# A change to a kernel

A Trainium2 kernel in raw Bass. Each change is traced through the code before it is run; then its result is given, and at the end why.

## The inputs

From the reference program:

~~~python
kernel_name = 'mk_prb_d1_jaxref_r8_723c67'
~~~

The reference program's inputs, by name, type and shape:

~~~text
L0_attn_x: float32 [8, 512, 128]
L0_attn_ln_g: float32 [128]
L0_attn_ln_b: float32 [128]
L0_attn_w_qkv: float32 [128, 384]
L0_attn_b_qkv: float32 [384]
L0_attn_w_rel: float32 [8, 16]
L0_attn_w_out: float32 [128, 128]
L0_attn_b_out: float32 [128]
L0_ffn_W_r: float32 [128, 128]
L0_ffn_W_k: float32 [128, 128]
L0_ffn_W_v: float32 [128, 128]
L0_ffn_mu_r: float32 [128]
L0_ffn_mu_k: float32 [128]
~~~

## The kernel

This version passes the check below.

~~~python
from contextlib import ExitStack
import numpy as np
import concourse.bass as bass
from concourse import mybir
B, T, C, H, HD = 8, 512, 128, 16, 8
P = 128
TB = T // P
G = H // 4
STEPS = G * TB
LEAD = 6
HALF = 64
H2 = H // 2
Q_PARTS = (0, 1, 0)
K_PARTS = (0, 0, 1)
NPROD = len(Q_PARTS)
KREL = NPROD * HD
KMAX = 2 * KREL
KROWS = KMAX + 2
SCORE_HEADS = (0, 2, 1, 3)
MAX_HEADS = (1, 3, 0, 2)
VW = 32
WARM_UP = 10
AV_AFTER = {"first": 2, "middle": 1, "last": 2}
RING = 16
EARLY = 4
EPS = 1e-5
SCALE = HD ** -0.5
W_Q, W_K, W_V, W_R, W_KF, W_VF, W_O = range(7)
C_G, C_B, C_BQ, C_BK, C_MUR, C_MUK = range(6)
PLAN = {
    0: [("xaT", "next"), None, None],
    1: [("q", "next"), None, None],
    2: [("k", "next"), ("m1", "this"), None],
    4: [("xnT", "next"), ("inv", "prev"), None],
    5: [None, ("o0", "end"), None],
    6: [("r", "next"), ("m2", "this"), None],
    8: [("kf", "next"), None, None],
    9: [("v", "next"), ("o1", "end"), None],
    10: [("out", "prev"), ("m3", "this"), None],
    12: [("kv", "next"), None, None],
    13: [("o2", "end"), None, None],
    14: [None, ("m0", "next"), None],
}
def plan(kind, unit, place):
    use = PLAN.get(unit, [None] * 3)[place]
    return None if use is None or use[1] in {"first": ("prev", "end"), "middle": ("end",), "last": ("next",)}[kind] else use
def bank(tile):
    return 1 if tile == 4 * STEPS - 1 else tile % 3
def since_bank(tile):
    back = 1
    while bank((tile - back) % (4 * STEPS)) != bank(tile):
        back += 1
    return back
def rows_of(head, count):
    first = HALF * (head % 2)
    return slice(first, first + count)
def build(nc, x, weights, cols, rows, rel_in, k_rel, ident, out, scratch, rel_scratch, o_scratch, inv_scratch):
    fp32, fp32r, i32 = mybir.dt.float32, mybir.dt.float32r, mybir.dt.int32
    ALU, ACT, AX = mybir.AluOpType, mybir.ActivationFunctionType, mybir.AxisListType
    ctx = ExitStack()
    with ctx:
        def sb(name, shape, dt=fp32):
            return ctx.enter_context(nc.sbuf_tensor(name, shape, dt))
        def sem(name):
            return ctx.enter_context(nc.semaphore(name))
        w_sb = sb("w_sb", [P, 7, C])
        c_sb = sb("c_sb", [P, 6])
        table_in = sb("table_in", [P, 1])
        mu_rest = sb("mu_rest", [P, 2])
        row_sb = sb("row_sb", [P, 2, C])
        idf = sb("idf", [P, P])
        rel_sb = sb("rel_sb", [2 * HD, P + T])
        kr_sb = sb("kr_sb", [KROWS - KREL, T])
        x_all = sb("x_all", [P, B, TB, C])
        stats = sb("stats", [P, B, TB, 6])
        moments = sb("moments", [P, B * TB, 2])
        lnw = sb("lnw", [P, 2, B * TB])
        lny = sb("lny", [P, 2, B * TB])
        lnt = sb("lnt", [P, 2, B * TB])
        x_less_mean = sb("x_less_mean", [P, TB, C])
        xn_tok = sb("xn_tok", [P, TB, C])
        xa_tok = sb("xa_tok", [P, TB, C])
        xnT = sb("xnT", [P, 1 + T])
        xaT = sb("xaT", [P, T])
        rel_full = sb("rel_full", [P, T])
        rel_parts = sb("rel_parts", [P, 2, T], fp32r)
        full = [sb(f"full_{n}", [P, T]) for n in "qk"]
        parts = [sb(f"parts_{n}", [P, 2, T], fp32r) for n in "qk"]
        Q = sb("Q", [P, H2, T], fp32r)
        K = sb("K", [P, H2, T], fp32r)
        negmax = sb("negmax", [P, 2, 16])
        nm_rows = sb("nm_rows", [16, 2, 2, P], fp32r)
        v_stage = sb("v_stage", [P, TB, C])
        V = sb("V", [P, TB, H, VW])
        probs = sb("probs", [P, RING, T])
        o_raw = sb("o_raw", [P, T])
        rsum = sb("rsum", [P, 2, TB, 4])
        sums = sb("sums", [P, T // HD])
        inv = sb("inv", [P, T // HD])
        oC = sb("oC", [P, T])
        invC = sb("invC", [P, T])
        o_n = sb("o_n", [P, TB, C])
        oT = sb("oT", [P, T])
        mix_a = sb("mix_a", [P, T])
        mix_b = sb("mix_b", [P, T])
        xrT = sb("xrT", [P, T])
        xkT = sb("xkT", [P, T])
        th = sb("th", [P, TB, C])
        gate = sb("gate", [P, TB, C])
        relu = sb("relu", [P, T])
        kact = sb("kact", [P, T])
        kv_sb = sb("kv_sb", [P, TB, C])
        ffn = sb("ffn", [P, TB, C])
        xb = sb("xb", [P, TB, C])
        res_next = sb("res_next", [P, TB, C])
        res = sb("res", [P, TB, C])
        y_sb = sb("y_sb", [P, TB, C])
        max_ps = ctx.enter_context(nc.psum_tensor("max_ps", [P, 3, T], fp32))
        sc_ps = ctx.enter_context(nc.psum_tensor("sc_ps", [P, 3, T], fp32))
        av_ps = ctx.enter_context(nc.psum_tensor("av_ps", [P, T], fp32))
        sh_ps = ctx.enter_context(nc.psum_tensor("sh_ps", [P, T], fp32))
        sh_tok = sh_ps[:, :].rearrange("p (j c) -> p j c", j=TB)
        sh_heads = sh_ps[:, :].rearrange("p (j h w) -> p j h w", j=TB, w=VW)
        sh_m = sh_ps[0:16, 0:P]
        def product_of(n, b):
            return sc_ps[:, 0, :] if n == 1 and isinstance(b, int) and b == 0 else sh_ps[:, :]
        x_first_loaded = sem("x_first_loaded")
        x_early_loaded = sem("x_early_loaded")
        x_late_loaded = sem("x_late_loaded")
        cols_loaded = sem("cols_loaded")
        qk_weights_loaded = sem("qk_weights_loaded")
        weights_loaded = sem("weights_loaded")
        rel_loaded = sem("rel_loaded")
        rows_loaded = sem("rows_loaded")
        ident_loaded = sem("ident_loaded")
        kr_loaded = sem("kr_loaded")
        krel_loaded = [sem(f"krel{n}_loaded") for n in range(2)]
        rel_written = sem("rel_written")
        qrel_loaded = [sem(f"qrel{n}_loaded") for n in range(2)]
        scratch_written = [sem(f"scratch_{n}_written") for n in "qk"]
        slab_loaded = [sem(f"slab{g}_loaded") for g in range(G)]
        m_loaded = [sem(f"m{g}_loaded") for g in range(G)]
        y_stored = sem("y_stored")
        max_tile = sem("max_tile")
        score_tile = sem("score_tile")
        av_step = sem("av_step")
        xnT_made = sem("xnT_made")
        xaT_made = sem("xaT_made")
        q_made = sem("q_made")
        k_made = sem("k_made")
        v_made = sem("v_made")
        r_made = sem("r_made")
        kf_made = sem("kf_made")
        kv_made = sem("kv_made")
        m_made = sem("m_made")
        o_made = sem("o_made")
        onT_made = sem("onT_made")
        out_made = sem("out_made")
        rows_maxed = sem("rows_maxed")
        probs_ready = sem("probs_ready")
        small_ready = sem("small_ready")
        zeros_ready = sem("zeros_ready")
        stats_ready = sem("stats_ready")
        ln_chain = sem("ln_chain")
        later_stats = sem("later_stats")
        newton_chain = sem("newton_chain")
        less_mean = sem("less_mean")
        xn_ready = sem("xn_ready")
        xa_ready = sem("xa_ready")
        xnT_ready = sem("xnT_ready")
        xaT_ready = sem("xaT_ready")
        full_ready = [sem(f"full_{n}_ready") for n in "qk"]
        high_ready = [sem(f"high_{n}_ready") for n in "qk"]
        parts_ready = [sem(f"parts_{n}_ready") for n in "qk"]
        rel_made = sem("rel_made")
        rel_full_ready = sem("rel_full_ready")
        rel_high_ready = sem("rel_high_ready")
        rel_parts_ready = sem("rel_parts_ready")
        m_high = sem("m_high")
        m_low = sem("m_low")
        v_staged = sem("v_staged")
        v_ready = sem("v_ready")
        mix_chain = sem("mix_chain")
        xr_ready = sem("xr_ready")
        xk_ready = sem("xk_ready")
        th_ready = sem("th_ready")
        relu_ready = sem("relu_ready")
        gate_ready = sem("gate_ready")
        kact_ready = sem("kact_ready")
        xb_ready = sem("xb_ready")
        kv_read = sem("kv_read")
        ffn_ready = sem("ffn_ready")
        res_next_ready = sem("res_next_ready")
        res_ready = sem("res_ready")
        o_raw_ready = sem("o_raw_ready")
        rsum_ready = sem("rsum_ready")
        o_written = sem("o_written")
        sums_loaded = sem("sums_loaded")
        inv_ready = sem("inv_ready")
        inv_written = sem("inv_written")
        o_loaded = sem("o_loaded")
        o_n_ready = sem("o_n_ready")
        oT_ready = sem("oT_ready")
        y_ready = sem("y_ready")
        waited = sem("waited")
        block = ctx.enter_context(nc.Block())
        def bodies(eng, body):
            body("first", 0)
            with eng.Fori(1, B - 1) as b:
                body("middle", b)
            body("last", B - 1)
        def chain(eng, sem_, base):
            done = [base]
            def link(ins):
                ins.then_inc(sem_, 1)
                done[0] = done[0] + 1
                eng.wait_ge(sem_, done[0])
            return link
        def positive(v):
            return not isinstance(v, int) or v > 0
        def slab_loads(b):
            return 64 * (b + 1)
        def by_head(tensor):
            return tensor.rearrange("(p h r) t -> p r h t", p=2, r=KREL)
        def load_rows(eng, operand, base, tensor, heads, signal):
            for p in range(2):
                first = HALF * p + base
                eng.dma_start(operand[first:first + KREL, heads, :].bitcast(fp32),
                              by_head(tensor)[p, :, heads]).then_inc(signal, 16)
        def write_part(eng, tensor, src, of, part, signal):
            slots = [a for a, which in enumerate(of) if which == part]
            step = slots[1] - slots[0] if len(slots) > 1 else 1
            rows_of_part = tensor.rearrange("(c a) t -> c a t", a=NPROD)[:, slots[0]:slots[-1] + 1:step, :]
            eng.dma_start(rows_of_part, src[:, part:part + 1, :].bitcast(fp32).to_broadcast([P, len(slots), T])).then_inc(signal, 16)
        def settle(eng):
            eng.sem_inc(waited, 1)
        @block.sync
        def _(sp):
            def write_scratch(n):
                for part in range(2):
                    write_part(sp, scratch[n], parts[n], (Q_PARTS, K_PARTS)[n], part, scratch_written[n])
            def load_slab(g):
                for n, operand in enumerate((Q, K)):
                    load_rows(sp, operand, 0, scratch[n], slice(2 * g, 2 * g + 2), slab_loaded[g])
            def load_m(g, b):
                after = (b - 1) * 4 * STEPS + 16 * (g + 1)
                if positive(after):
                    sp.wait_ge(score_tile, after)
                    settle(sp)
                for p, ready in enumerate((m_high, m_low)):
                    sp.wait_ge(ready, 4 * b + g + 1)
                    settle(sp)
                    sp.dma_start(Q[KMAX + p::HALF, 2 * g:2 * g + 2, :].bitcast(fp32),
                                 nm_rows[:, g % 2, p, :].bitcast(fp32)).then_inc(m_loaded[g], 16)
            def slab(g, b):
                after = (b - 1) * 4 * STEPS + 16 * (g + 1)
                if positive(after):
                    sp.wait_ge(score_tile, after)
                    settle(sp)
                load_slab(g)
            raw = o_scratch.rearrange("(h w) t -> h w t", w=VW)
            def write_o(g, b):
                sp.wait_ge(o_raw_ready, 4 * b + g + 1)
                settle(sp)
                if g == 0 and positive(b):
                    sp.wait_ge(o_loaded, 32 * b)
                    settle(sp)
                sp.dma_start(o_scratch[P * g:P * (g + 1)], o_raw[:, :]).then_inc(o_written, 16)
            def load_sums(b):
                sp.wait_ge(o_written, 64 * (b + 1))
                settle(sp)
                if positive(b):
                    sp.wait_ge(inv_ready, b)
                    settle(sp)
                sp.dma_start(sums[:, :], raw[:, HD, :].rearrange("h (e t) -> h e t", e=HD)).then_inc(sums_loaded, 16)
            def write_inv(b):
                sp.wait_ge(inv_ready, b + 1)
                settle(sp)
                if positive(b):
                    sp.wait_ge(o_loaded, 32 * b)
                    settle(sp)
                sp.dma_start(inv_scratch.rearrange("h (e t) -> (h e) t", e=HD), inv[:, :]).then_inc(inv_written, 16)
            def load_o(b):
                sp.wait_ge(inv_written, 16 * (b + 1))
                settle(sp)
                if positive(b):
                    sp.wait_ge(oT_ready, b)
                    settle(sp)
                sp.dma_start(oC[:, :], raw[:, 0:HD, :]).then_inc(o_loaded, 16)
                sp.dma_start(invC[:, :], inv_scratch[:, None, :].to_broadcast([H, HD, T])).then_inc(o_loaded, 16)
            def store(b):
                sp.wait_ge(y_ready, b + 1)
                settle(sp)
                sp.dma_start(out[bass.ds(b, 1)].rearrange("o (j p) c -> p (o j) c", p=P), y_sb[:, :, :]).then_inc(y_stored, 16)
            sp.dma_start(x_all[:, 0], x[0].rearrange("(j p) c -> p j c", p=P)).then_inc(x_first_loaded, 16)
            sp.dma_start(rel_sb[:, :], rel_in).then_inc(rel_loaded, 16)
            sp.dma_start(idf[:, :], ident).then_inc(ident_loaded, 16)
            sp.dma_start(kr_sb[:, :], k_rel).then_inc(kr_loaded, 16)
            sp.dma_start(w_sb[:, 0:W_V, :], weights[:, 0:W_V, :]).then_inc(qk_weights_loaded, 16)
            sp.dma_start(x_all[:, 1:EARLY], x[1:EARLY].rearrange("b (j p) c -> p b j c", p=P)).then_inc(x_early_loaded, 16)
            def load_krel(hs, signal):
                for p in range(2):
                    first = HALF * p + KREL
                    sp.dma_start(K[first:first + KROWS - KREL, hs, :].bitcast(fp32),
                                 kr_sb[:, None, :].to_broadcast([KROWS - KREL, hs.stop - hs.start, T])).then_inc(signal, 16)
            first, others = slice(0, 2), slice(2, H2)
            sp.wait_ge(kr_loaded, 16)
            load_krel(first, krel_loaded[0])
            sp.wait_ge(rel_high_ready, 1)
            write_part(sp, rel_scratch, rel_parts, Q_PARTS, 0, rel_written)
            sp.wait_ge(rel_parts_ready, 1)
            write_part(sp, rel_scratch, rel_parts, Q_PARTS, 1, rel_written)
            sp.wait_ge(high_ready[0], 1)
            write_part(sp, scratch[0], parts[0], Q_PARTS, 0, scratch_written[0])
            sp.wait_ge(parts_ready[0], 1)
            write_part(sp, scratch[0], parts[0], Q_PARTS, 1, scratch_written[0])
            sp.dma_start(w_sb[:, W_V:, :], weights[:, W_V:, :]).then_inc(weights_loaded, 16)
            sp.wait_ge(rel_written, 32)
            load_rows(sp, Q, KREL, rel_scratch, first, qrel_loaded[0])
            sp.wait_ge(scratch_written[0], 32)
            load_rows(sp, Q, 0, scratch[0], first, slab_loaded[0])
            sp.wait_ge(scratch_written[1], 32)
            load_slab(1)
            load_krel(others, krel_loaded[1])
            load_rows(sp, Q, KREL, rel_scratch, others, qrel_loaded[1])
            load_slab(2)
            load_slab(3)
            load_m(0, 0)
            def body(kind, b):
                if kind != "first":
                    write_o(3, b - 1)
                    load_sums(b - 1)
                if kind == "last":
                    load_m(1, b)
                    write_inv(b - 1)
                    load_o(b - 1)
                    load_m(2, b)
                    store(b - 1)
                    load_m(3, b)
                    return
                for g in range(G):
                    sp.wait_ge(slab_loaded[g], slab_loads(b))
                    settle(sp)
                sp.wait_ge(parts_ready[0], b + 2)
                settle(sp)
                write_scratch(0)
                load_m(1, b)
                sp.wait_ge(parts_ready[1], b + 2)
                settle(sp)
                write_scratch(1)
                for n in range(2):
                    sp.wait_ge(scratch_written[n], 32 * (b + 2))
                    settle(sp)
                slab(0, b + 1)
                if kind != "first":
                    write_inv(b - 1)
                    load_o(b - 1)
                write_o(0, b)
                load_m(2, b)
                slab(1, b + 1)
                write_o(1, b)
                if kind != "first":
                    store(b - 1)
                load_m(3, b)
                slab(2, b + 1)
                write_o(2, b)
                load_m(0, b + 1)
                slab(3, b + 1)
            bodies(sp, body)
            store(B - 1)
            sp.wait_ge(y_stored, 16 * B)
        @block.tensor
        def _(pe):
            last_use = []
            def take_bank(name, b):
                if last_use:
                    before, of = last_use
                    count = of + 1
                    if before[0] == "m":
                        done, count = m_low, 4 * of + int(before[1]) + 1
                    elif before[0] == "o" and before[1].isdigit():
                        done, count = o_n_ready, int(before[1]) + 1
                    elif before in ("q", "k"):
                        n = "qk".index(before)
                        done, count = (full_ready[n], of) if positive(of) else (parts_ready[n], 1)
                    else:
                        done = {"xnT": xnT_ready, "xaT": xaT_ready, "v": v_staged, "r": th_ready, "kf": relu_ready,
                                "kv": kv_read, "onT": oT_ready, "out": y_ready}[before]
                    pe.wait_ge(done, count)
                last_use[:] = name, b
            def transposes(src, made, ready=None, base=0):
                for j in range(TB):
                    if ready is not None:
                        pe.wait_ge(ready, base + j + 1)
                    last = nc.tensor.transpose(sh_ps[:, j * P:(j + 1) * P], src[:, j * P:(j + 1) * P], idf[:, :])
                last.then_inc(made, 1)
            def by_token(lhs, w, made):
                for j in range(TB):
                    last = nc.tensor.matmul(sh_ps[:, j * P:(j + 1) * P], lhs[:, j * P:(j + 1) * P],
                                            w_sb[:, w, :], start=True, stop=True)
                last.then_inc(made, 1)
            def by_channel(w, rhs, made):
                nc.tensor.matmul(sh_ps[:, :], w_sb[:, w, :], rhs[:, :], start=True, stop=True).then_inc(made, 1)
            flat = "p j c -> p (j c)"
            def use(name, b):
                if name == "inv":
                    return
                take_bank(name, b)
                if name == "xnT":
                    transposes(xn_tok[:, :, :].rearrange(flat), xnT_made, xn_ready, 4 * b)
                elif name == "xaT":
                    transposes(xa_tok[:, :, :].rearrange(flat), xaT_made, xa_ready, 4 * b)
                elif name == "q":
                    pe.wait_ge(xaT_ready, b + 1)
                    by_channel(W_Q, xaT, q_made)
                elif name == "k":
                    by_channel(W_K, xaT, k_made)
                elif name == "v":
                    by_token(xaT, W_V, v_made)
                elif name == "r":
                    pe.wait_ge(xr_ready, b + 1)
                    by_token(xrT, W_R, r_made)
                elif name == "kf":
                    pe.wait_ge(xk_ready, b + 1)
                    by_channel(W_KF, xkT, kf_made)
                elif name == "kv":
                    pe.wait_ge(kact_ready, b + 1)
                    by_token(kact, W_VF, kv_made)
                elif name[0] == "m":
                    g = int(name[1])
                    pe.wait_ge(rows_maxed, b * 4 * STEPS + 16 * (g + 1))
                    nc.tensor.transpose(sh_m, negmax[:, g % 2, :], idf[:, :]).then_inc(m_made, 1)
                elif name == "onT":
                    pe.wait_ge(o_n_ready, 4)
                    transposes(o_n[:, :, :].rearrange(flat), onT_made)
                elif name == "out":
                    pe.wait_ge(oT_ready, b + 1)
                    by_token(oT, W_O, out_made)
                else:
                    pe.wait_ge(o_raw_ready, 4 * b + int(name[1]) + 1)
                    transposes(o_raw, o_made)
            def max_tile_of(tile, b):
                g, i = tile // 16, tile % 16 // 4
                head = 4 * g + MAX_HEADS[tile % 4]
                n = b * 4 * STEPS + tile
                if tile % 16 == 0:
                    pe.wait_ge(slab_loaded[g], slab_loads(b))
                    if isinstance(b, int) and b == 0 and g < 2:
                        pe.wait_ge(krel_loaded[g], 32)
                        pe.wait_ge(qrel_loaded[g], 32)
                free = n - since_bank(tile) + 1
                if positive(free):
                    pe.wait_ge(rows_maxed, free)
                part = rows_of(head, KMAX)
                nc.tensor.matmul(max_ps[:, bank(tile), :], Q[part, head // 2, i * P:(i + 1) * P], K[part, head // 2, :],
                                 start=True, stop=True).then_inc(max_tile, 1)
            def score_tile_of(s, b, i):
                g, kt = s // 4, s % 4
                n = b * 4 * STEPS + 4 * s + i
                if kt == 0 and i == 0:
                    pe.wait_ge(m_loaded[g], 32 * (b + 1))
                free = n - since_bank(4 * s + i) + 1
                if positive(free):
                    pe.wait_ge(probs_ready, free)
                head = 4 * g + SCORE_HEADS[i]
                part = rows_of(head, KROWS)
                nc.tensor.matmul(sc_ps[:, bank(4 * s + i), :], K[part, head // 2, kt * P:(kt + 1) * P], Q[part, head // 2, :],
                                 start=True, stop=True).then_inc(score_tile, 1)
            def av(s, b):
                g, kt = s // 4, s % 4
                pe.wait_ge(probs_ready, b * 4 * STEPS + 4 * s + 4)
                if kt == 0:
                    pe.wait_ge(v_ready, 4 * b + g + 1)
                    if positive(4 * b + g):
                        pe.wait_ge(o_raw_ready, 4 * b + g)
                for i, hg in enumerate(SCORE_HEADS):
                    last = nc.tensor.matmul(av_ps[VW * hg:VW * (hg + 1), :], V[:, kt, 4 * g + hg, :],
                                            probs[:, (4 * s + i) % RING, :], start=kt == 0, stop=kt == TB - 1)
                last.then_inc(av_step, 1)
            def keep_warm(count):
                for _ in range(count):
                    nc.tensor.transpose(av_ps[:, 0:P], idf[:, :], idf[:, :])
            pe.wait_ge(rel_loaded, 16)
            nc.tensor.matmul(sc_ps[:, 1, :], rel_sb[:, 0:P], rel_sb[:, P:], start=True, stop=True).then_inc(rel_made, 1)
            pe.wait_ge(ident_loaded, 16)
            keep_warm(WARM_UP)
            use("xaT", 0)
            keep_warm(4)
            pe.wait_ge(qk_weights_loaded, 16)
            use("q", 0)
            nc.tensor.matmul(sc_ps[:, 0, :], w_sb[:, W_K, :], xaT[:, :], start=True, stop=True).then_inc(k_made, 1)
            use("xnT", 0)
            keep_warm(52)
            pe.wait_ge(parts_ready[1], 1)
            pe.wait_ge(rel_full_ready, 1)
            pe.wait_ge(weights_loaded, 16)
            between = {2: "v", 6: "r", 10: "kf", 16: "m0", 20: "kv"}
            for t in range(4 * LEAD):
                max_tile_of(t, 0)
                if t in between:
                    use(between[t], 0)
            def body(kind, b):
                of = {"prev": b - 1, "this": b, "next": b + 1, "end": b}
                last_use[:] = ("kv" if kind == "first" else "m0"), b
                for s in range(STEPS):
                    for i in range(4):
                        ahead = 4 * (s + LEAD) + i
                        if ahead < 4 * STEPS:
                            max_tile_of(ahead, b)
                        elif kind != "last":
                            max_tile_of(ahead - 4 * STEPS, b + 1)
                        score_tile_of(s, b, i)
                        if i == AV_AFTER[kind] and s > 0:
                            av(s - 1, b)
                        elif i == AV_AFTER[kind] and kind != "first":
                            av(STEPS - 1, b - 1)
                        if i < 3 and plan(kind, s, i) is not None:
                            name, whose = plan(kind, s, i)
                            use(name, of[whose])
            bodies(pe, body)
            av(STEPS - 1, B - 1)
            for name in ("o3", "onT", "out"):
                use(name, B - 1)
        @block.scalar
        def _(act):
            def exp_tile(s, b, i):
                n = b * 4 * STEPS + 4 * s + i
                if i == 0:
                    before = b * STEPS + s - RING // 4 + 1
                    if positive(before):
                        act.wait_ge(av_step, before)
                act.wait_ge(score_tile, n + 1)
                nc.scalar.activation(probs[:, (4 * s + i) % RING, :], sc_ps[:, bank(4 * s + i), :], ACT.Exp,
                                     scale=SCALE).then_inc(probs_ready, 1)
            def read_av(s, b):
                act.wait_ge(av_step, b * STEPS + s + 1)
                n = 4 * b + s // 4
                if isinstance(b, int) and b == B - 1 and s >= 4:
                    act.wait_ge(o_made, s // 4)
                elif positive(n):
                    act.wait_ge(o_written, 16 * n)
                nc.scalar.copy(o_raw[:, :], av_ps[:, :]).then_inc(o_raw_ready, 1)
            def read_out(name, b):
                if name == "xnT":
                    act.wait_ge(xnT_made, b + 1)
                    if positive(b):
                        act.wait_ge(xk_ready, b)
                    ins, done = nc.scalar.copy(xnT[:, 1:], sh_ps[:, :]), xnT_ready
                elif name == "xaT":
                    act.wait_ge(xaT_made, b + 1)
                    if positive(b):
                        act.wait_ge(v_made, b)
                    ins, done = nc.scalar.activation(xaT[:, :], sh_ps[:, :], ACT.Identity, bias=c_sb[:, C_B:C_B + 1],
                                                     scale=c_sb[:, C_G:C_G + 1]), xaT_ready
                elif name in ("q", "k"):
                    n = "qk".index(name)
                    act.wait_ge((q_made, k_made)[n], b + 1)
                    bias = c_sb[:, (C_BQ, C_BK)[n]:(C_BQ, C_BK)[n] + 1]
                    if positive(b):
                        act.wait_ge(parts_ready[n], b)
                        ins, done = nc.scalar.activation(full[n][:, :], product_of(n, b), ACT.Identity, bias=bias), full_ready[n]
                    else:
                        ins, done = nc.scalar.activation(parts[n][:, 0, :], product_of(n, b), ACT.Identity,
                                                         bias=bias), high_ready[n]
                elif name == "r":
                    act.wait_ge(r_made, b + 1)
                    if positive(b):
                        act.wait_ge(gate_ready, b)
                    ins, done = nc.scalar.activation(th[:, :, :], sh_tok, ACT.Tanh, scale=0.5), th_ready
                elif name == "kf":
                    act.wait_ge(kf_made, b + 1)
                    if positive(b):
                        act.wait_ge(kact_ready, b)
                    ins, done = nc.scalar.activation(relu[:, :], sh_ps[:, :], ACT.Relu), relu_ready
                elif name == "v":
                    act.wait_ge(v_made, b + 1)
                    if positive(4 * b):
                        act.wait_ge(v_ready, 4 * b)
                    ins, done = nc.scalar.copy(v_stage[:, :, :], sh_tok), v_staged
                elif name == "kv":
                    act.wait_ge(kv_made, b + 1)
                    if positive(b):
                        act.wait_ge(ffn_ready, b)
                    ins, done = nc.scalar.copy(kv_sb[:, :, :], sh_tok), kv_read
                elif name == "onT":
                    act.wait_ge(onT_made, 1)
                    act.wait_ge(out_made, b)
                    ins, done = nc.scalar.copy(oT[:, :], sh_ps[:, :]), oT_ready
                elif name[0] == "m":
                    g = int(name[1])
                    act.wait_ge(m_made, 4 * b + g + 1)
                    before = b if g >= 2 else b - 1
                    if positive(before + (g >= 2)):
                        act.wait_ge(m_loaded[(g + 2) % 4], 32 * (before + 1))
                    ins, done = nc.scalar.copy(nm_rows[:, g % 2, 0, :], sh_m), m_high
                else:
                    return
                ins.then_inc(done, 1)
            act.dma_start(c_sb[:, :], cols).then_inc(cols_loaded, 16)
            act.dma_start(x_all[:, EARLY:], x[EARLY:].rearrange("b (j p) c -> p b j c", p=P)).then_inc(x_late_loaded, 16)
            act.dma_start(row_sb[:, :, :], rows.partition_broadcast(P)).then_inc(rows_loaded, 16)
            act.wait_ge(cols_loaded, 16)
            nc.scalar.activation(table_in[:, :], c_sb[:, 0:1], ACT.Exp)
            act.wait_ge(rel_made, 1)
            nc.scalar.activation(rel_full[:, :], sc_ps[:, 1, :], ACT.Identity, scale=1.0 / SCALE).then_inc(rel_full_ready, 1)
            for name in ("xaT", "q", "k"):
                read_out(name, 0)
            for part, done in enumerate((high_ready, parts_ready)):
                act.wait_ge(done[1], 1)
                write_part(act, scratch[1], parts[1], K_PARTS, part, scratch_written[1])
            read_out("xnT", 0)
            act.wait_ge(scratch_written[1], 32)
            load_rows(act, K, 0, scratch[1], slice(0, 2), slab_loaded[0])
            for name in ("v", "r", "kf", "m0", "kv"):
                read_out(name, 0)
            def body(kind, b):
                of = {"prev": b - 1, "this": b, "next": b + 1, "end": b}
                for s in range(STEPS):
                    for i in range(4):
                        exp_tile(s, b, i)
                        if i == AV_AFTER[kind] and s % 4 == 0 and s > 0:
                            read_av(s - 1, b)
                        elif i == AV_AFTER[kind] and s == 0 and kind != "first":
                            read_av(STEPS - 1, b - 1)
                        if i < 3 and plan(kind, s, i) is not None:
                            name, whose = plan(kind, s, i)
                            read_out(name, of[whose])
            bodies(act, body)
            read_av(STEPS - 1, B - 1)
            read_out("onT", B - 1)
        @block.vector
        def _(dve):
            ln = chain(dve, ln_chain, 0)
            def raw_statistics(bs):
                for b in bs:
                    for j in range(TB):
                        nc.vector.bn_stats(stats[:, b, j, :], x_all[:, b, j, :]).then_inc(stats_ready, 1)
            def scales(bs):
                return (a[:, :, bs[0] * TB:(bs[-1] + 1) * TB] for a in (lnw, lny, lnt))
            def statistics(bs):
                n0, n1 = bs[0] * TB, (bs[-1] + 1) * TB
                dve.wait_ge(stats_ready, n1)
                for n in range(n0, n1):
                    last = nc.vector.bn_aggr(moments[:, n, :], stats[:, n // TB, n % TB, :])
                ln(last)
                var = moments[:, n0:n1, 1]
                w, y, _ = scales(bs)
                nc.vector.tensor_scalar(lnw[:, 0, n0:n1], var, EPS, None, ALU.add)
                ln(nc.vector.tensor_scalar(lnw[:, 1, n0:n1], var, 1.0 + EPS, EPS * EPS, ALU.mult, ALU.add))
                ln(nc.vector.tensor_scalar(y.bitcast(i32), w.bitcast(i32), -0.5, float(0x5f3759df), ALU.mult, ALU.add))
            def newton(bs, steps):
                w, y, t = scales(bs)
                for _ in range(steps):
                    ln(nc.vector.scalar_tensor_tensor(t, y, -0.5, y, ALU.mult, ALU.mult))
                    ln(nc.vector.tensor_tensor(t, t, w, ALU.mult))
                    ln(nc.vector.scalar_tensor_tensor(y, t, 1.5, y, ALU.add, ALU.mult))
            def normalise(which):
                for j in range(TB):
                    nc.vector.tensor_scalar((xn_tok, xa_tok)[which][:, j, :], x_all[:, 0, j, :], moments[:, j, 0:1],
                                            lny[:, which, j:j + 1],
                                            ALU.subtract, ALU.mult).then_inc((xn_ready, xa_ready)[which], 1)
            def reduce_tile(tile, b):
                n = b * 4 * STEPS + tile
                pos, i = tile // 4, tile % 4
                g = pos // 4
                if pos % 4 == 0 and i == 0:
                    before = 4 * b + g - 1
                    if positive(before):
                        dve.wait_ge(m_made, before)
                dve.wait_ge(max_tile, n + 1)
                hg = MAX_HEADS[i]
                col = 8 * (hg % 2) + 4 * (hg // 2) + pos % 4
                nc.vector.tensor_reduce(negmax[:, g % 2, col:col + 1], max_ps[:, bank(tile), :], AX.X, ALU.max,
                                        negate=True).then_inc(rows_maxed, 1)
            def read_out(name, b):
                if name == "out":
                    dve.wait_ge(out_made, b + 1)
                    dve.wait_ge(res_ready, b + 1)
                    if positive(b):
                        dve.wait_ge(y_stored, 16 * b)
                    ins = nc.vector.tensor_tensor(y_sb[:, :, :], sh_tok, res[:, :, :], ALU.add)
                    ins.then_inc(y_ready, 1)
                elif name[0] == "m":
                    g = int(name[1])
                    dve.wait_ge(m_high, 4 * b + g + 1)
                    before = b if g >= 2 else b - 1
                    if positive(before + (g >= 2)):
                        dve.wait_ge(m_loaded[(g + 2) % 4], 32 * (before + 1))
                    nc.vector.tensor_tensor(nm_rows[:, g % 2, 1, :], sh_m, nm_rows[:, g % 2, 0, :].bitcast(fp32),
                                            ALU.subtract).then_inc(m_low, 1)
                    return
                elif name == "inv":
                    dve.wait_ge(sums_loaded, 16 * (b + 1))
                    if positive(b):
                        dve.wait_ge(inv_written, 16 * b)
                    nc.vector.reciprocal(inv[:, :], sums[:, :]).then_inc(inv_ready, 1)
                elif name[0] == "o":
                    g = int(name[1])
                    dve.wait_ge(o_made, g + 1)
                    nc.vector.reciprocal(rsum[:, g % 2], sh_heads[:, :, :, HD]).then_inc(rsum_ready, 1)
                    dve.wait_ge(rsum_ready, g + 1)
                    heads = o_n[:, :, :].rearrange("p j (h d) -> p j h d", d=HD)[:, :, 4 * g:4 * g + 4, :]
                    ins = nc.vector.tensor_tensor(heads, sh_heads[:, :, :, 0:HD],
                                                  rsum[:, g % 2][:, :, :, None].to_broadcast([P, TB, 4, HD]), ALU.mult)
                    ins.then_inc(o_n_ready, 1)
            dve.wait_ge(x_first_loaded, 16)
            raw_statistics([0])
            statistics([0])
            newton([0], 3)
            dve.wait_ge(cols_loaded, 16)
            normalise(1)
            normalise(0)
            dve.wait_ge(x_early_loaded, 16)
            raw_statistics(range(1, EARLY))
            for n in range(2):
                dve.wait_ge(high_ready[n], 1)
                bias = (C_BQ, C_BK)[n]
                nc.vector.scalar_tensor_tensor(parts[n][:, 1, :], product_of(n, 0), c_sb[:, bias:bias + 1],
                                               parts[n][:, 0, :].bitcast(fp32), ALU.add, ALU.subtract).then_inc(parts_ready[n], 1)
            dve.wait_ge(x_late_loaded, 16)
            raw_statistics(range(EARLY, B))
            statistics(range(1, B))
            dve.sem_inc(later_stats, 1)
            for t in range(4 * LEAD):
                reduce_tile(t, 0)
                if t == 16:
                    read_out("m0", 0)
            def body(kind, b):
                of = {"prev": b - 1, "this": b, "next": b + 1, "end": b}
                held = None
                for s in range(STEPS):
                    for i in range(4):
                        ahead = 4 * (s + LEAD) + i
                        if ahead < 4 * STEPS:
                            reduce_tile(ahead, b)
                        elif kind != "last":
                            reduce_tile(ahead - 4 * STEPS, b + 1)
                        if held is not None:
                            read_out(*held)
                            held = None
                        if i < 3 and plan(kind, s, i) is not None:
                            name, whose = plan(kind, s, i)
                            if name[0] == "m":
                                held = name, of[whose]
                            else:
                                read_out(name, of[whose])
            bodies(dve, body)
            read_out("o3", B - 1)
            read_out("out", B - 1)
        @block.gpsimd
        def _(pool):
            def cast(dst, src):
                settle(pool)
                return nc.gpsimd.tensor_scalar(dst, src, 1.0, 0.0, ALU.mult, ALU.add)
            def newton_others():
                pool.wait_ge(later_stats, 1)
                settle(pool)
                w, y, t = (a[:, :, TB:] for a in (lnw, lny, lnt))
                link = chain(pool, newton_chain, 0)
                for _ in range(3):
                    link(nc.gpsimd.tensor_tensor(t, y, y, ALU.mult))
                    link(nc.gpsimd.tensor_tensor(t, t, w, ALU.mult))
                    link(nc.gpsimd.tensor_scalar(t, t, -0.5, 1.5, ALU.mult, ALU.add))
                    link(nc.gpsimd.tensor_tensor(y, y, t, ALU.mult))
            def normalise(b):
                def by_token(a):
                    return a[:, :, None].to_broadcast([P, TB, C])
                tokens = bass.ds(b * TB, TB)
                nc.gpsimd.tensor_tensor(x_less_mean[:, :, :], x_all[:, bass.ds(b, 1)].rearrange("p o j c -> p (o j) c"),
                                        by_token(moments[:, tokens, 0]), ALU.subtract).then_inc(less_mean, 1)
                for which, dst, made, ready in ((1, xa_tok, xaT_made, xa_ready), (0, xn_tok, xnT_made, xn_ready)):
                    pool.wait_ge(less_mean, b)
                    pool.wait_ge(made, b)
                    settle(pool)
                    nc.gpsimd.tensor_tensor(dst[:, :, :], x_less_mean[:, :, :], by_token(lny[:, which, tokens]),
                                            ALU.mult).then_inc(ready, 4)
            def split(n, b):
                pool.wait_ge(full_ready[n], b)
                pool.wait_ge(scratch_written[n], 32 * b)
                p = parts[n]
                cast(p[:, 0, :], full[n][:, :]).then_inc(high_ready[n], 1)
                pool.wait_ge(high_ready[n], b + 1)
                nc.gpsimd.tensor_tensor(p[:, 1, :], full[n][:, :], p[:, 0, :].bitcast(fp32), ALU.subtract).then_inc(parts_ready[n], 1)
            def place_v(g, b):
                pool.wait_ge(v_staged, b + 1)
                after = (b - 1) * STEPS + 4 * (g + 1)
                if positive(after):
                    pool.wait_ge(av_step, after)
                cols_of = slice(4 * HD * g, 4 * HD * (g + 1))
                for j in range(TB):
                    last = nc.gpsimd.tensor_tensor(V[:, j, 4 * g:4 * g + 4, 0:HD],
                                                   v_stage[:, j, cols_of].rearrange("p (h d) -> p h d", d=HD),
                                                   row_sb[:, 0, cols_of].rearrange("p (h d) -> p h d", d=HD), ALU.add)
                last.then_inc(v_ready, 1)
            def mix(b):
                pool.wait_ge(xnT_ready, b + 1)
                link = chain(pool, mix_chain, 2 * b)
                for n, (mu, dst, made, ready) in enumerate(((C_MUR, xrT, r_made, xr_ready), (C_MUK, xkT, kf_made, xk_ready))):
                    if n == 1:
                        pool.wait_ge(xr_ready, b + 1)
                    elif positive(b):
                        pool.wait_ge(xk_ready, b)
                    settle(pool)
                    nc.gpsimd.tensor_scalar(mix_a[:, :], xnT[:, 1:], c_sb[:, mu:mu + 1], 0.0, ALU.mult, ALU.add)
                    link(nc.gpsimd.tensor_scalar(mix_b[:, :], xnT[:, 0:T], mu_rest[:, n:n + 1], 0.0, ALU.mult, ALU.add))
                    if positive(b):
                        pool.wait_ge(made, b)
                    nc.gpsimd.tensor_tensor(dst[:, :], mix_a[:, :], mix_b[:, :], ALU.add).then_inc(ready, 1)
            def x_and_bias(b):
                if positive(b):
                    pool.wait_ge(res_next_ready, b)
                    settle(pool)
                nc.gpsimd.tensor_tensor(xb[:, :, :], x_all[:, bass.ds(b, 1)].rearrange("p o j c -> p (o j) c"),
                                        row_sb[:, 1:2, :].to_broadcast([P, TB, C]), ALU.add).then_inc(xb_ready, 1)
            def gate_of(b):
                pool.wait_ge(th_ready, b + 1)
                if positive(b):
                    pool.wait_ge(ffn_ready, b)
                settle(pool)
                nc.gpsimd.tensor_scalar(gate[:, :, :], th[:, :, :], 0.5, 0.5, ALU.mult, ALU.add).then_inc(gate_ready, 1)
            def square(b):
                pool.wait_ge(relu_ready, b + 1)
                if positive(b):
                    pool.wait_ge(kv_made, b)
                nc.gpsimd.tensor_tensor(kact[:, :], relu[:, :], relu[:, :], ALU.mult).then_inc(kact_ready, 1)
            def gated(b):
                pool.wait_ge(kv_read, b + 1)
                pool.wait_ge(gate_ready, b + 1)
                if positive(b):
                    pool.wait_ge(res_next_ready, b)
                nc.gpsimd.tensor_tensor(ffn[:, :, :], kv_sb[:, :, :], gate[:, :, :], ALU.mult).then_inc(ffn_ready, 1)
            def residual(b):
                pool.wait_ge(ffn_ready, b + 1)
                pool.wait_ge(xb_ready, b + 1)
                if positive(b):
                    pool.wait_ge(res_ready, b)
                nc.gpsimd.tensor_tensor(res_next[:, :, :], ffn[:, :, :], xb[:, :, :], ALU.add).then_inc(res_next_ready, 1)
            def normalise_o(b):
                pool.wait_ge(o_loaded, 32 * (b + 1))
                if positive(b):
                    pool.wait_ge(out_made, b)
                nc.gpsimd.tensor_tensor(oT[:, :], oC[:, :], invC[:, :], ALU.mult).then_inc(oT_ready, 1)
            def hand_over(b):
                pool.wait_ge(res_next_ready, b + 1)
                if positive(b):
                    pool.wait_ge(y_ready, b)
                settle(pool)
                cast(res[:, :, :], res_next[:, :, :]).then_inc(res_ready, 1)
            nc.gpsimd.memset(xnT[:, 0:1], 0.0).then_inc(zeros_ready, 1)
            nc.gpsimd.memset(V[:, :, :, HD:VW], 0.0).then_inc(zeros_ready, 1)
            pool.wait_ge(zeros_ready, 2)
            nc.gpsimd.memset(V[:, :, :, HD:HD + 1], 1.0).then_inc(zeros_ready, 1)
            pool.wait_ge(zeros_ready, 3)
            pool.wait_ge(cols_loaded, 16)
            for n, c in enumerate((C_MUR, C_MUK)):
                nc.gpsimd.tensor_scalar(mu_rest[:, n:n + 1], c_sb[:, c:c + 1], -1.0, 1.0, ALU.mult,
                                        ALU.add).then_inc(small_ready, 1)
            pool.wait_ge(small_ready, 2)
            pool.wait_ge(xa_ready, TB)
            pool.wait_ge(rel_full_ready, 1)
            cast(rel_parts[:, 0, :], rel_full[:, :]).then_inc(rel_high_ready, 1)
            pool.wait_ge(rel_high_ready, 1)
            nc.gpsimd.tensor_tensor(rel_parts[:, 1, :], rel_full[:, :], rel_parts[:, 0, :].bitcast(fp32),
                                    ALU.subtract).then_inc(rel_parts_ready, 1)
            mix(0)
            pool.wait_ge(rows_loaded, 16)
            place_v(0, 0)
            gate_of(0)
            square(0)
            for g in range(1, G):
                place_v(g, 0)
            x_and_bias(0)
            newton_others()
            normalise(1)
            gated(0)
            residual(0)
            def body(kind, b):
                if kind == "middle":
                    normalise(b + 1)
                if kind != "first":
                    place_v(3, b)
                if kind != "last":
                    split(0, b + 1)
                    split(1, b + 1)
                    mix(b + 1)
                if kind != "first":
                    normalise_o(b - 1)
                if kind != "last":
                    place_v(0, b + 1)
                    gate_of(b + 1)
                    square(b + 1)
                hand_over(b)
                if kind != "last":
                    x_and_bias(b + 1)
                    gated(b + 1)
                    residual(b + 1)
                    place_v(1, b + 1)
                    place_v(2, b + 1)
            bodies(pool, body)
def kernel(L0_attn_x, L0_attn_ln_g, L0_attn_ln_b, L0_attn_w_qkv, L0_attn_b_qkv, L0_attn_w_rel, L0_attn_w_out,
           L0_attn_b_out, L0_ffn_W_r, L0_ffn_W_k, L0_ffn_W_v, L0_ffn_mu_r, L0_ffn_mu_k):
    import concourse.bacc as bacc
    from concourse.bass_utils import run_bass_kernel_spmd
    a = np.asarray
    w = a(L0_attn_w_qkv).reshape(C, 3, H, HD)
    bias = a(L0_attn_b_qkv).reshape(3, H, HD)
    def by_half(m):
        return np.moveaxis(m.reshape(*m.shape[:-2], H2, 2, HD), -2, -3).reshape(*m.shape[:-2], C)
    weights = np.stack([by_half(w[:, 0]), by_half(w[:, 1]), w[:, 2].reshape(C, C), a(L0_ffn_W_r).T,
                        a(L0_ffn_W_k).T, a(L0_ffn_W_v).T, a(L0_attn_w_out)], axis=1)
    cols = np.stack([a(L0_attn_ln_g), a(L0_attn_ln_b), by_half(bias[0]), by_half(bias[1]), a(L0_ffn_mu_r),
                     a(L0_ffn_mu_k)], axis=1)
    rows = np.stack([bias[2].reshape(C), a(L0_attn_b_out)])
    div = np.exp(np.arange(0, HD, 2, dtype=np.float32) * np.float32(-np.log(10000.0) / HD)).astype(np.float64)
    angle = div[:, None] * np.arange(T)
    sin, cos = np.sin(angle), np.cos(angle)
    rel_in = np.zeros((2, HD, C + T), np.float32)
    rel_in[:, :, C:] = np.stack([np.stack([sin, -cos], 1), np.stack([cos, sin], 1)]).reshape(2, HD, T)
    w_rel = a(L0_attn_w_rel).reshape(HD // 2, 2, H)
    for d in range(HD):
        for which in range(2):
            of_dim = np.zeros((H, HD), np.float32)
            of_dim[:, d] = w_rel[d // 2, which]
            rel_in[which, d, :C] = by_half(of_dim)
    rel_in = rel_in.reshape(2 * HD, C + T)
    key = np.stack([cos, sin], 1).reshape(HD, T).astype(np.float32)
    high = ((key.view(np.uint32) + np.uint32(0x800)) & np.uint32(0xfffff000)).view(np.float32)
    low = key - high
    k_rel = np.concatenate([np.stack([(high, low)[p] for p in K_PARTS], axis=1).reshape(KREL, T), np.ones((2, T), np.float32)])
    ins = {"x": a(L0_attn_x), "weights": weights, "cols": cols, "rows": rows, "rel_in": rel_in, "k_rel": k_rel,
           "ident": np.eye(P, dtype=np.float32)}
    ins = {n: np.ascontiguousarray(v) for n, v in ins.items()}
    nc = bacc.Bacc("TRN2", target_bir_lowering=False, num_devices=1)
    aps = {n: nc.dram_tensor(n, v.shape, mybir.dt.from_np(v.dtype), kind="ExternalInput").ap() for n, v in ins.items()}
    out = nc.dram_tensor("out", (B, T, C), mybir.dt.float32, kind="ExternalOutput").ap()
    scratch = nc.dram_tensor("scratch", (2, NPROD * C, T), mybir.dt.float32, kind="Internal").ap()
    rel_scratch = nc.dram_tensor("rel_scratch", (NPROD * C, T), mybir.dt.float32, kind="Internal").ap()
    o_scratch = nc.dram_tensor("o_scratch", (G * P, T), mybir.dt.float32, kind="Internal").ap()
    inv_scratch = nc.dram_tensor("inv_scratch", (H, T), mybir.dt.float32, kind="Internal").ap()
    build(nc, *(aps[n] for n in ("x", "weights", "cols", "rows", "rel_in", "k_rel", "ident")), out, scratch, rel_scratch, o_scratch,
          inv_scratch)
    return run_bass_kernel_spmd(nc, [ins], core_ids=[0]).results[0]["out"]
~~~

## The check

Each version is built for the chip and then run in the instruction-level simulator with its race detector on. The run must end, and the outputs must be finite and agree with the reference within bounds. A version can fail by a data race, a semaphore race, a deadlock, NaN or inf, wrong values, a read of memory that it has not written, or a refusal by the build. The simulator fills memory that was never written with NaN and refuses most reads of bytes that still belong to an earlier tile.

## Change 1, to the kernel above

~~~diff
--- before.py
+++ after.py
@@ -499,6 +499,10 @@
                 max_tile_of(t, 0)
                 if t in between:
                     use(between[t], 0)
+                else:
+                    for p in (1, 0):
+                        half = rows_of((MAX_HEADS[t % 4] + p) % 2, KMAX)
+                        nc.tensor.matmul(av_ps[:, :], Q[half, 0, 0:P], K[half, 0, :], start=True, stop=True)
             def body(kind, b):
                 of = {"prev": b - 1, "this": b, "next": b + 1, "end": b}
                 last_use[:] = ("kv" if kind == "first" else "m0"), b
~~~

### Trace

1. The only hunk sits in the tensor engine's preamble loop `for t in range(4 * LEAD)`. Its new `else` issues two matmuls into `av_ps[:, :]` (128 partitions, 512 fp32, one whole bank), reading `Q[half, 0, 0:P]` and `K[half, 0, :]`. No semaphore, tile or shape is added.

2. Trips: `4 * LEAD` is 24, and `between` has the keys 2, 6, 10, 16, 20. The branch runs on 19 trips, giving 38 matmuls. `KMAX = 2 * 3 * 8 = 48`, so `rows_of(0, 48)` is 0:48 and `rows_of(1, 48)` is 64:112. The operands are [48, 128] and [48, 512], the fp32r shapes of `max_tile_of`; the output fills one 2 KiB bank. Each operand is legal for its memory.

3. Are the operand bytes loaded at t=0? `max_tile_of(0, 0)` precedes and waits `slab_loaded[0]` at `slab_loads(0) = 64`. The increments are two 16s for Q on sync and two 16s for K on scalar, which makes 64. It also waits `krel_loaded[0]` at 32 and `qrel_loaded[0]` at 32. Slot 0 rows 0:24 and 64:88 come from the slabs, and rows 24:48 and 88:112 from the rel loads. Everything read is written and waited for.

4. Can a later DMA overwrite them during the reads? `load_m(0, 0)` writes Q rows 48, 49, 112 and 113, outside 0:48 and 64:112. `slab(0, 1)` waits `score_tile` at 0 + 16. Those score matmuls follow the preamble on the tensor queue, and the Trainium skill's TensorE page says matmuls start and complete in program order. The `score_tile` wait therefore covers these reads.

5. Does another engine touch `av_ps` meanwhile? Only `read_av` does, through `act.wait_ge(av_step, b * STEPS + s + 1)`. The first `av_step` increment comes from `av(0, 0)` in the body, after all 38 matmuls in order. There is no cross-engine overlap here.

6. Does leftover data enter the real sums? `av(0, 0)` uses `start=kt == 0`, on four 32-partition column tiles that cover all 512 columns. Each clears its own quadrant's bits and overwrites. The values are discarded.

7. Could the added work block? It neither waits nor signals, so the `rows_maxed` and `take_bank` counts stay as they were. No cycle arises.

8. Which row tiles do the two new matmuls use? At t=0, `MAX_HEADS[0]` is 1: p=1 gives (1+1)%2 = 0, rows 0:48; p=0 gives 1, rows 64:112. At t=1 head 3 gives the same pair. At t=3 head 2 gives first half 1, then half 0. At t=23, 23 % 4 = 3, again half 1 then half 0. Every trip places two consecutive matmuls in different row tiles, start partitions 0 and 64, with the same bank as output.

9. Does anything order that pair? Between them there is no `wait_ge` and no other instruction. Program order alone is the candidate. The TensorE page describes matmuls from distinct row groups as running concurrently, a few ns apart at the start, so completion order does not keep their writes apart. The PSUM page states that different row tiles may not access one bank at the same time, that software must synchronise them, and that two such writes to one bank × quadrant raise a collision at 4 or more columns. Here there are 512 columns and all four quadrants.

10. Do existing matmuls do likewise? Max tiles 1 (head 3, half 1) and 2 (head 0, half 0) change halves, but `bank(1)=1` and `bank(2)=2`. Reuse of a bank waits on `rows_maxed`, and the score tiles use `sc_ps` with `probs_ready`. The AV matmuls contract over all 128 partitions, and the `keep_warm` transposes into `av_ps` use the full `idf`. Each switch of row half has its own bank or a semaphore; only the new pair has neither.

11. Weighing: data loading, reuse, results and progress all close. The remaining fault is the row-tile pair in the `av_ps` bank, met first at t=0 and repeated on 19 trips. The values are discarded, so wrong outputs would not be the first sign. The forecast is a PSUM bank conflict; the doubt is whether the detector tracks two writes of the same engine.

Verdict before the run: it fails with a data race (chance of passing: 35 in 100).

### Result

The version failed with a data race.

~~~text
PsumBankConflict: PSUM bank conflict (core 0): PE WRITE(av_ps) and the earlier PE WRITE(av_ps) both use PSUM bank 6, partitions 0-31, and nothing orders them: the earlier instruction is PE instruction #79 and engine PE is only synchronized with PE instructions through #25. PSUM collision: two Tensor Engine matmuls from different row tiles (stationary operands at SBUF partitions 0 and 64, tiling mode 64x128) write the same PSUM bank quadrant (partitions 0-127 and 0-127) without ordering. The PE array runs different row tiles of one tiling mode concurrently; on trn2 this is NRT error 1004 (PSUM_COLLISION) at 4 or more fp32 columns per matmul and silently wrong sums at 1-2 columns.
Prior Instruction I-502 :  PE Matmult out=[dt.float32@av_ps_set:[[512, 128], [1, 512]]] in=[dt.float32r@K_set:[[4096, 48], [1, 512]], dt.float32r@Q_set:[[4096, 48], [1, 128]]] start_tensor_calc=True stop_tensor_calc=True tile_size=(64, 128) tile_position=(0, 0) 
Current Instruction I-503 :  PE Matmult out=[dt.float32@av_ps_set:[[512, 128], [1, 512]]] in=[dt.float32r@K_set+262144:[[4096, 48], [1, 512]], dt.float32r@Q_set+262144:[[4096, 48], [1, 128]]] start_tensor_calc=True stop_tensor_calc=True tile_size=(64, 128) tile_position=(64, 0) 
~~~

## Trying a fix

Steps 8 and 9 found it: I-502 and I-503 are the p=1 and p=0 matmuls at t=0, at rows 0 and 64, both writing av_ps, bank 6. PE is synchronized only through #25, before #79. A completion wait must follow every such write, across trips too.

~~~diff
--- before.py
+++ after.py
@@ -204,4 +204,5 @@
         y_ready = sem("y_ready")
         waited = sem("waited")
+        warm_chain = sem("warm_chain")
         block = ctx.enter_context(nc.Block())
         def bodies(eng, body):
@@ -496,4 +497,5 @@
             pe.wait_ge(weights_loaded, 16)
             between = {2: "v", 6: "r", 10: "kf", 16: "m0", 20: "kv"}
+            warm = chain(pe, warm_chain, 0)
             for t in range(4 * LEAD):
                 max_tile_of(t, 0)
@@ -503,5 +505,5 @@
                     for p in (1, 0):
                         half = rows_of((MAX_HEADS[t % 4] + p) % 2, KMAX)
-                        nc.tensor.matmul(av_ps[:, :], Q[half, 0, 0:P], K[half, 0, :], start=True, stop=True)
+                        warm(nc.tensor.matmul(av_ps[:, :], Q[half, 0, 0:P], K[half, 0, :], start=True, stop=True))
             def body(kind, b):
                 of = {"prev": b - 1, "this": b, "next": b + 1, "end": b}
~~~

Each of the 38 matmuls increments warm_chain on completion, and the tensor queue waits for that count before anything follows, so both halves still run but never overlap in av_ps, within a trip or across trips. Only PE raises and awaits the counts 1 to 38, so no cycle arises. The new risks are one more semaphore and a hidden conflict with the 128-row writes before or after the loop; the former already ran ahead of the reported pair without complaint. Chance of passing: 92 in 100.

The patched version passed the check.

The run confirms that completion waits clear the conflict; the patched version was not run on a chip. The patch cures the fault but orders more than needed: "A completion wait must follow every such write" is false. Eleven joins between trips keep one half, such as t=3 to t=4, and the last write has no successor in the loop, so 12 of the 38 waits could go. The pair's concurrent run is given up.

## Why change 1 failed

The deciding rule is in the Trainium skill's PSUM page: different row tiles may not access one bank at the same time, and software must order them. Queue order is not enough. Before the change, max tiles that switched halves went to different banks or waited on `rows_maxed`, and the warm-up transposes into `av_ps` used all 128 rows.

A chip would be harmed: the skill page measured error 1004 for this pattern at 4 or more columns. On a chip: not run.

The trace in hindsight. Steps 8 and 9 decided it, and both hold. Step 10 is false in "only the new pair has neither". Trip 0 ends on half 1 in `av_ps` and trip 1 begins on half 0 there. The max tile between them does not wait either: `since_bank(1)` is 2, so `free` is 1 - 2 + 1 = 0. That crossing between trips is unordered as well, and the patched version's waits on `warm_chain` order it too. The other counts hold: 19 trips, 38 matmuls, `slab_loaded[0]` at 64. The result settles step 11's doubt: the checker does track two writes of the tensor engine.

To carry over. When a change leaves matmuls in different row tiles of one tiling mode (here operands that start at partitions 0 and 64), check whether any two from different row tiles write the same PSUM bank and quadrant with no completion wait that orders them, across loop trips as well; tensor queue order does not protect different row tiles.
